# A change to a kernel

A Trainium2 kernel in Tile for eight cores. Each change is traced through the code before it is run; then its result is given, and at the end why.

## The inputs

From the reference program:

~~~python
kernel_name = 'mk_adaln_d1_jaxref_r8_9ca452'
_drawn_inputs = setup_float32
def setup_float32(seed: int=0):
    np.random.seed(seed)
    _w = jnp.asarray
    def _L0_attn_setup():
        import jax, jax.numpy as jnp
        import numpy as np
        B, T, C, H = (2, 256, 128, 16)
        D_K = C // H
        key = jax.random.key(0)
        kx, kq, kk, kv, ko = jax.random.split(key, 5)
        std_qkv = (2.0 / (C + H * D_K)) ** 0.5
        std_o = (2.0 / (H * D_K + C)) ** 0.5
        return {'x': jax.random.normal(kx, (B, T, C), dtype=jnp.float32), 'Q': jax.random.normal(kq, (C, H, D_K), dtype=jnp.float32) * std_qkv, 'K': jax.random.normal(kk, (C, H, D_K), dtype=jnp.float32) * std_qkv, 'V': jax.random.normal(kv, (C, H, D_K), dtype=jnp.float32) * std_qkv, 'O': jax.random.normal(ko, (H * D_K, C), dtype=jnp.float32) * std_o}
    _L0_attn_in = _L0_attn_setup()
    def _L0_ffn_setup():
        import jax, jax.numpy as jnp
        import numpy as np
        E = 8
        K = 2
        CAP_FACTOR = 1.0
        key = jax.random.key(0)
        ks = jax.random.split(key, 5)
        B, T, C, H = (4, 256, 128, 512)
        x = jax.random.normal(ks[0], (B, T, C), dtype=jnp.float32)
        Wr = jax.random.normal(ks[1], (C, E), dtype=jnp.float32) * 0.02
        br = jnp.zeros((E,), jnp.float32)
        W1 = jax.random.normal(ks[2], (E, C, H), dtype=jnp.float32) * 0.02
        b1 = jnp.zeros((E, H), jnp.float32)
        W2 = jax.random.normal(ks[3], (E, H, C), dtype=jnp.float32) * 0.02
        b2 = jnp.zeros((E, C), jnp.float32)
        return {'x': x, 'Wr': Wr, 'br': br, 'W1': W1, 'b1': b1, 'W2': W2, 'b2': b2}
    _L0_ffn_in = _L0_ffn_setup()
    _L0_c = _w((lambda *s: np.random.randn(*s).astype(np.float32) * 0.05)(8, 128))
    _L0_wmod = _w((lambda *s: np.random.randn(*s).astype(np.float32) * 0.05)(128, 6 * 128) * 128 ** (-0.5))
    _d = {'L0_attn_x': _L0_attn_in['x'], 'L0_attn_Q': _L0_attn_in['Q'], 'L0_attn_K': _L0_attn_in['K'], 'L0_attn_V': _L0_attn_in['V'], 'L0_attn_O': _L0_attn_in['O'], 'L0_ffn_Wr': _L0_ffn_in['Wr'], 'L0_ffn_br': _L0_ffn_in['br'], 'L0_ffn_W1': _L0_ffn_in['W1'], 'L0_ffn_b1': _L0_ffn_in['b1'], 'L0_ffn_W2': _L0_ffn_in['W2'], 'L0_ffn_b2': _L0_ffn_in['b2'], 'L0_c': _L0_c, 'L0_wmod': _L0_wmod}
    _x0 = _d['L0_attn_x']
    _d['L0_attn_x'] = jax.random.normal(jax.random.fold_in(jax.random.key(0), 1), (8, 512, 128), dtype=_x0.dtype)
    del _x0
    return _d
def setup_float32(seed=0):
    import zlib
    import numpy as np
    out = dict(_drawn_inputs(seed))
    spreads = {'L0_ffn_br': (0.0, 0.498), 'L0_ffn_b1': (0.0, 0.8), 'L0_ffn_b2': (0.0, 0.588)}
    factors = {'L0_ffn_Wr': 4.224, 'L0_ffn_W1': 7.452, 'L0_ffn_W2': 6.787}
    for name, (base, spread) in spreads.items():
        noise = np.random.default_rng([zlib.crc32(name.encode()), seed]).standard_normal(out[name].shape)
        drawn = base * np.exp(spread * noise) if base else spread * noise
        out[name] = jnp.asarray(drawn.astype(out[name].dtype))
    for name, factor in factors.items():
        out[name] = (out[name] * factor).astype(out[name].dtype)
    return out
def setup_inputs():
    return {k: jnp.asarray(v).astype(jnp.bfloat16) for k, v in setup_float32(0).items()}
~~~

## The kernel

This version passes the check below. Lines that stand in the diff are not repeated here, as marked.

~~~python
from concourse import mybir
import concourse.bass as bass
F32 = mybir.dt.float32
BF = mybir.dt.bfloat16
FH = mybir.dt.float16
I32 = mybir.dt.int32
U32 = mybir.dt.uint32
AF = mybir.ActivationFunctionType
ALU = mybir.AluOpType
AX = mybir.AxisListType
ENG = mybir.EngineType
B, T, C, H, D, E, HID = 8, 512, 128, 16, 8, 8, 512
CAP = 1024
NTB = T // 128
SCALE = 8.0 ** 0.5
ALLC = [list(range(8))]
WARM0 = 10
KEEP = 0
def input_shard_spec():
    b = ("core_a", "core_b", "hbm")
    return {"L0_attn_x": (b, None, None), "L0_c": (b, None)}
def bc(ap, axis, n):
    a = ap.unsqueeze(axis)
    shp = list(a.shape)
    shp[axis] = n
    return a.to_broadcast(shp)
def ix(t, i):
    n = len(t.shape) - 2
    names = " ".join("abcd"[:n])
    if isinstance(i, int):
        return t[:, i] if n == 1 else t[:, i].rearrange("p %s -> p (%s)" % (names, names))
    return t[:, bass.ds(i, 1)].rearrange("p o %s -> p (o %s)" % (names, names))
def kernel(tc, ins, outs):
    nc = tc.nc
    out = outs[0]
    sb_cm = tc.sbuf_pool(name="cst", bufs=1)
    wk_cm = tc.sbuf_pool(name="wk", bufs=2)
    pp_cm = tc.sbuf_pool(name="pp", bufs=6)
    psS_cm = tc.psum_pool(name="psS", bufs=3)
    psO_cm = tc.psum_pool(name="psO", bufs=1)
    psM_cm = tc.psum_pool(name="psM", bufs=1)
    with sb_cm as cst, wk_cm as wk, pp_cm as pp, psS_cm as psS, psO_cm as psO, psM_cm as psM:
        man = tc.manual_schedule(engines={ENG.PE, ENG.Activation, ENG.DVE, ENG.Pool})
        man.__enter__()
        def ct(shape, dt, name):
            return cst.tile(shape, dt, name=name)
        def mt(name="m", dt=F32):
            return psM.tile([128, 512], dt, name=name, tag="m")
        def st2(name="s"):
            return psS.tile([128, 2, 512], F32, name=name, tag="s")
        x_sb = ct([128, NTB, C], BF, "x_sb")
        xv = ins["L0_attn_x"][0, :, :].rearrange("(n p) c -> p n c", p=128)
        c_sb = ct([128, 1], BF, "c_sb")
        wmod = ct([128, 6 * C], BF, "wmod")
        q_w = ct([128, C], BF, "q_w")
        k_w = ct([128, C], BF, "k_w")
        v_w = ct([128, C], BF, "v_w")
        o_w = ct([128, C], BF, "o_w")
        nc.sync.dma_start(out=x_sb[:, 0:2], in_=xv[:, 0:2])
        nc.scalar.dma_start(out=c_sb[:], in_=ins["L0_c"][:, :].rearrange("o c -> c o"))
        nc.sync.dma_start(out=x_sb[:, 2:4], in_=xv[:, 2:4])
        nc.scalar.dma_start(out=wmod[:], in_=ins["L0_wmod"][:, :])
        nc.sync.dma_start(out=k_w[:], in_=ins["L0_attn_K"][:, :, :].rearrange("c h d -> c (h d)"))
        nc.sync.dma_start(out=q_w[:], in_=ins["L0_attn_Q"][:, :, :].rearrange("c h d -> c (h d)"))
        nc.sync.dma_start(out=v_w[:], in_=ins["L0_attn_V"][:, :, :].rearrange("c h d -> c (h d)"))
        nc.sync.dma_start(out=o_w[:], in_=ins["L0_attn_O"][:, :])
        wr_sb = ct([128, E], BF, "wr_sb")
        nc.sync.dma_start(out=wr_sb[:], in_=ins["L0_ffn_Wr"][:, :])
        br_sb = ct([128, E], BF, "br_sb")
        nc.sync.dma_start(out=br_sb[:], in_=ins["L0_ffn_br"][:].unsqueeze(0).to_broadcast([128, E]))
        w1 = ct([128, E, HID], BF, "w1")
        w2 = ct([128, E, 4, C], BF, "w2")
        b1r = ct([98, E, 128], BF, "b1r")
# ... lines 74 to 85 stand in the diff
        wq16 = ct([128, 4, 4, 32], FH, "wq16")
        wv16 = ct([128, C], FH, "wv16")
        zer = ct([128, 512], BF, "zer")
        ex = ct([128, 1], F32, "ex")
        sc2 = ct([128, 2], BF, "sc2")
        one4 = ct([128, 4], F32, "one4")
        modc = ct([128, 4], F32, "modc")
        mv1 = ct([128, NTB, 2], F32, "mv1")
        rs1 = ct([128, NTB], F32, "rs1")
        h1T = ct([128, T], FH, "h1T")
        qT = ct([128, 4, T], FH, "qT")
        kT = ct([128, 4, T], FH, "kT")
# ... lines 98 to 103 stand in the diff
        V.memset(one4[:], 0.0)
        V.memset(one4[:, 1:4:2], 1.0)
# ... lines 106 to 116 stand in the diff
            V.bn_stats(sts[tb][:], x_sb[:, tb, :])
        def aggr(tb):
            V.bn_aggr(mv1[:, tb, :], sts[tb][:])
        def eps(a):
            t = slice(2 * a, 2 * a + 2)
            V.tensor_scalar(rs1[:, t], mv1[:, t, 1], 1e-5, None, ALU.add)
            G.tensor_tensor(rs1[:, t], rs1[:, t], mhalf[:, t], ALU.pow)
        stat(0)
        stat(1)
        aggr(0)
        aggr(1)
        eps(0)
        V.tensor_scalar(ex[:], ex[:], 1.0, None, ALU.add)
        stat(2)
        V.reciprocal(ex[:], ex[:])
        stat(3)
        V.tensor_tensor(sc2[:, 0:1], ex[:], c_sb[:], ALU.mult)
        aggr(2)
        aggr(3)
        V.scalar_tensor_tensor(sc2[:, 1:2], ex[:], c_sb[:], sc2[:, 0:1], ALU.mult, ALU.subtract)
        eps(1)
        cols = {0: 0, 1: 1, 3: 2, 4: 3}
        for j, s in cols.items():
# ... lines 140 to 145 stand in the diff
        norm(0)
        norm(1)
        V.tensor_tensor(modc[:], mps[:, 0:4], one4[:], ALU.add)
        norm(2)
# ... lines 150 to 157 stand in the diff
                nc.tensor.matmul(ps[:, g // 2, (g % 2) * 256:(g % 2) * 256 + 256], w[:, g].rearrange("p a b -> p (a b)"),
                                 h1T[:, a * 256:(a + 1) * 256], start=True, stop=True)
            o = dst[:, :, a * 256:(a + 1) * 256]
            i = ps[:].rearrange("p a (b t) -> p (a b) t", b=2)
            if eng == "act":
                nc.scalar.copy(o, i)
            else:
                V.tensor_copy(o, i)
        def vproj(a):
            ps = mt("vp")
            for i in range(2):
                tb = 2 * a + i
                nc.tensor.matmul(ps[:, i * 128:(i + 1) * 128], h1T[:, tb * 128:(tb + 1) * 128], wv16[:], start=True, stop=True)
# ... lines 171 to 232 stand in the diff
        mx = ct([128, NTB, 8], F32, "mx")
        mi = ct([128, NTB, 8], U32, "mi")
        chk = ct([128, NTB, H + 1], F32, "chk")
        pairs = []
        for tb in range(NTB):
            nu = tb + 1
            seq = [(g, zb) for g in range(4) for zb in range(nu)]
            for ch in range(nu):
                pairs.append((tb, seq[4 * ch:4 * ch + 4], ch == 0, ch == nu - 1))
        ptiles = {}
        otile = {}
        def emit_s(p):
            tb, ub, first, last = pairs[p]
            ss = [st2() for _ in range(2)]
            for i, (g, zb) in enumerate(ub):
                for hh in range(4):
                    r = slice(32 * hh, 32 * hh + D)
                    nc.tensor.matmul(ss[hh // 2][:, hh % 2, i * 128:(i + 1) * 128], kT[r, g, zb * 128:(zb + 1) * 128],
                                     qT[r, g, tb * 128:(tb + 1) * 128], start=True, stop=True)
            dg = [i for i, (g, zb) in enumerate(ub) if zb == tb]
            for k in range(2):
                pt = pp.tile([128, 2, 512], BF, name="pt", tag="p")
                nc.scalar.activation(pt[:], ss[k][:], AF.Exp, scale=SCALE)
                stp = (dg[1] - dg[0]) if len(dg) > 1 else 1
                d = pt[:].rearrange("p j (u t) -> p j u t", u=4)[:, :, dg[0]:dg[-1] + 1:stp, :]
                if tb == 0 and k == 1:
                    nc.vector.tensor_tensor(d, d, triz[:].unsqueeze(1).unsqueeze(1).to_broadcast([128, 2, 4, 128]), ALU.mult)
                else:
                    nc.gpsimd.affine_select(out=d, in_=d, pattern=[[0, 2], [0, len(dg)], [1, 128]], compare_op=ALU.is_ge, fill=0.0, base=0, channel_multiplier=-1)
                ptiles[p, k] = pt
        def emit_pv(p):
            tb, ub, first, last = pairs[p]
            if first:
                otile[tb] = psO.tile([128, 512], F32, name="o_ps", tag="o")
                nc.tensor.matmul(otile[tb][:], zer[:, 0:128], zer[:], start=True, stop=False)
            o = otile[tb]
            for _ in range(KEEP):
                nc.tensor.matmul(o[:, 144:512], zer[:, 0:128], zer[:, 0:368], start=False, stop=False)
            for k in range(2):
                pt = ptiles[p, k]
                for j in range(2):
                    for i, (g, zb) in enumerate(ub):
                        h = 4 * g + 2 * k + j
                        nc.tensor.matmul(o[:, h * 9:h * 9 + 9], pt[:, j, i * 128:(i + 1) * 128], va[:, zb, h, :], start=False,
                                         stop=(last and k == 1 and j == 1 and i == len(ub) - 1))
        def normalize(tb, ov, chk_):
            nc.vector.reciprocal(ix(chk_, tb)[:, 0:H], ov[:, :, 8])
            on = wk.tile([128, H, D], F32, name="on", tag="on")
            nc.vector.tensor_tensor(on[:], ov[:, :, 0:8], bc(ix(chk_, tb)[:, 0:H], 2, D), ALU.mult)
            return on
        def post(tb, on):
            yield
            tp = mt("otp")
            nc.tensor.transpose(tp[:, 0:128], on[:].rearrange("p h d -> p (h d)"), identf[:])
            oT = wk.tile([128, 128], FH, name="oT", tag="oT")
            nc.vector.tensor_copy(oT[:], tp[:, 0:128])
            yield
            ap = mt("ap")
            nc.tensor.matmul(ap[:, 0:128], oT[:], o16[:], start=True, stop=True)
            nc.vector.tensor_tensor(ix(x2, tb), ap[:, 0:128], ix(x_sb, tb), ALU.add)
            st = wk.tile([128, 6], F32, name="st", tag="st")
            nc.vector.bn_stats(st[:], ix(x2, tb))
            mv = wk.tile([128, 2], F32, name="mv", tag="mv")
            nc.vector.bn_aggr(mv[:], st[:])
            ve = wk.tile([128, 1], F32, name="ve", tag="ve")
            nc.vector.tensor_scalar(ve[:], mv[:, 1:2], 1e-5, None, ALU.add)
            rs = ix(chk, tb)[:, H:H + 1]
            nc.gpsimd.tensor_tensor(rs, ve[:], mhalf[:, 0:1], ALU.pow)
            n = wk.tile([128, C], F32, name="n", tag="n")
            nc.vector.tensor_scalar(n[:], ix(x2, tb), mv[:, 0:1], rs, ALU.subtract, ALU.mult)
            yield
            tp = mt("tp2")
            nc.tensor.transpose(tp[:, 0:128], n[:], identf[:])
            h2f = wk.tile([128, 128], F32, name="h2f", tag="h2f")
            nc.vector.tensor_scalar(h2f[:], tp[:, 0:128], cbp, sbp, ALU.mult, ALU.add)
            nc.gpsimd.tensor_copy(ix(h2T, tb), h2f[:])
            yield
            lp = mt("lp")
            nc.tensor.matmul(lp[:, 0:E], h2f[:], wrf[:], start=True, stop=True)
            nc.vector.tensor_tensor(ix(lg, tb), lp[:, 0:E], br_sb[:], ALU.add)
            nc.vector.max(ix(mx, tb), ix(lg, tb))
            nc.vector.max_index(ix(mi, tb), ix(mx, tb), ix(lg, tb))
# ... lines 315 to 320 stand in the diff
                nc.tensor.matmul(z[:, j, :], ix(b1r, e)[r], ind[r, :], start=True, stop=False)
        def w1_main(z, a, e, hid):
            we = ix(w1, e)
            for hb in range(4):
                nc.tensor.matmul(z[:, hb // 2, (hb % 2) * 256:(hb % 2) * 256 + 256], we[:, hb * 128:(hb + 1) * 128],
                                 h2T[:, 2 * a:2 * a + 2, :].rearrange("p a t -> p (a t)"), start=False, stop=(hb % 2 == 1))
            nc.scalar.activation(hid[:].rearrange("p a t -> p (a t)"), z[:].rearrange("p a t -> p (a t)"), AF.Gelu)
        def w1_unit(z, i, a, e, hid):
            w1_bias(z, i, e)
            w1_main(z, a, e, hid)
        def w2_unit(y, hid, e):
            we = ix(w2, e)
            for t2 in range(2):
                for hb in range(4):
                    nc.tensor.matmul(y[:, t2 * 128:(t2 + 1) * 128], hid[:, hb, t2 * 128:(t2 + 1) * 128], we[:, hb * 128:(hb + 1) * 128],
                                     start=(hb == 0), stop=(hb == 3))
        def emit_w1(q):
            us = units[2 * q:2 * q + 2]
            zs = [st2("z") for _ in us]
# ... lines 340 to 367 stand in the diff
                emit_s(p)
            else:
                emit_w1(0)
            slot(p, 0)
            emit_pv(p - 1)
            tb, _, _, last = pairs[p - 1]
            if last:
                on = normalize(tb, otile[tb][:, 0:144].rearrange("p (h e) -> p h e", e=9), chk)
                gens[tb] = post(tb, on)
                next(gens[tb])
            slot(p, 1)
            slot(p, 2)
        g3 = gens[3]
        emit_w1(1)
        next(g3)
        emit_w2(0, to_sbuf, (0,))
        next(g3)
        emit_w2(0, to_sbuf, (1,))
        emit_w1(2)
        next(g3)
        emit_w2(1, to_sbuf, (0,))
# ... lines 389 to 394 stand in the diff
        nc.vector.scalar_tensor_tensor(ok[:], chf, 1e30, ok[:], ALU.is_le, ALU.mult)
        bad = ct([128, 1], F32, "bad")
        nc.vector.tensor_reduce(bad[:], ok[:], AX.X, ALU.add)
        badb = ct([128, 1], BF, "badb")
        nc.vector.tensor_scalar(badb[:], bad[:], NTB * (H + 1) - 0.5, None, ALU.is_lt)
        fps = mt("fps")
        nc.tensor.matmul(fps[0:1, 0:1], badb[:], ones[:, 0:1], start=True, stop=True)
# ... lines 402 to 407 stand in the diff
            oall = ct([128, NTB * H, D + 1], F32, "oall")
            cmask = ct([128, 896], F32, "cmask")
            nc.vector.memset(cmask[:], 0.0)
            nc.gpsimd.affine_select(out=cmask[:], in_=cmask[:], pattern=[[-1, 896]], compare_op=ALU.is_ge, fill=-1e37, base=384, channel_multiplier=1)
            qf = ct([128, T], F32, "qf")
            kf = ct([128, T], F32, "kf")
            with tc.For_i(0, 4, 1) as g:
                for w, f in ((wk16, kf), (wq16, qf)):
                    ps = st2("kqf")
                    nc.tensor.matmul(ps[:, 0, :], w[:, bass.ds(g, 1)].rearrange("p o a b -> p (o a b)"), h1T[:], start=True, stop=True)
                    nc.vector.tensor_copy(f[:], ps[:, 0, :])
                with tc.For_i(0, NTB, 1) as tb:
                    qs = wk.tile([128, 128], F32, name="qs", tag="qs")
                    nc.vector.tensor_copy(qs[:], qf[:, bass.ds(tb * 128, 128)])
                    for hh in range(4):
                        r = slice(32 * hh, 32 * hh + D)
                        s = st2("sf")
                        nc.tensor.matmul(s[:, 0, :], qs[r, :], kf[r, :], start=True, stop=True)
                        sm = wk.tile([128, T], F32, name="sm", tag="sm")
                        nc.vector.tensor_tensor(sm[:], s[:, 0, :], cmask[:, bass.ds(384 - tb * 128, T)], ALU.add)
                        nb = wk.tile([128, 1], F32, name="nb", tag="nb")
                        nc.vector.tensor_reduce(nb[:], sm[:], AX.X, ALU.max)
                        nc.vector.tensor_scalar(nb[:], nb[:], -SCALE, None, ALU.mult)
                        pf = wk.tile([128, T], BF, name="pf", tag="pf")
                        nc.scalar.activation(pf[:], sm[:], AF.Exp, scale=SCALE, bias=nb[:])
                        tp = mt("ptp", BF)
                        for zb in range(NTB):
                            nc.tensor.transpose(tp[:, zb * 128:(zb + 1) * 128], pf[:, zb * 128:(zb + 1) * 128], identb[:])
                        pT = wk.tile([128, T], BF, name="pT", tag="pT")
                        nc.vector.tensor_copy(pT[:], tp[:])
                        o = psO.tile([128, 512], F32, name="of", tag="o")
                        for zb in range(NTB):
                            nc.tensor.matmul(o[:, 0:9], pT[:, zb * 128:(zb + 1) * 128],
                                             va[:, zb, bass.ds(g * 4 + hh, 1), :].rearrange("p o e -> p (o e)"), start=(zb == 0), stop=(zb == NTB - 1))
                        nc.vector.tensor_copy(oall[:, bass.ds(tb * H + g * 4 + hh, 1), :].rearrange("p o e -> p (o e)"), o[:, 0:9])
            with tc.For_i(0, NTB, 1) as tb:
                ov = oall[:, bass.ds(tb * H, H), :]
                for _ in post(tb, normalize(tb, ov, chk)):
                    pass
            b1c = ct([128, E, 4], BF, "b1c")
            nc.sync.dma_start(out=b1c[:], in_=ins["L0_ffn_b1"][:, :].rearrange("e (r p) -> p e r", p=128), allow_slow_non_contiguous=True)
            b1f = ct([128, E * 4], F32, "b1f")
            nc.vector.tensor_copy(b1f[:], b1c[:].rearrange("p e r -> p (e r)"))
            with tc.For_i(0, E, 1) as e:
                z = st2("zf")
                hid = pp.tile([128, 4, 256], BF, name="hidf", tag="p")
                we = ix(w1, e)
                for hb in range(4):
                    zz = z[:, hb // 2, (hb % 2) * 256:(hb % 2) * 256 + 256]
                    nc.tensor.matmul(zz, we[:, hb * 128:(hb + 1) * 128], h2T[:, 0:2, :].rearrange("p a t -> p (a t)"), start=True, stop=True)
                    nc.scalar.activation(hid[:, hb, :], zz, AF.Gelu, bias=b1f[:, bass.ds(e * 4 + hb, 1)])
# ... lines 459 to 505 stand in the diff
        nc.vector.tensor_reduce(pre[:], pm_[:].rearrange("p r e -> p e r"), AX.X, ALU.add)
        rk = ct([128, NTB, E], F32, "rk")
        nc.vector.tensor_tensor(rk[:], rk0[:], bc(pre[:], 1, NTB), ALU.add)
        wt = ct([128, NTB, E], F32, "wt")
        nc.vector.scalar_tensor_tensor(wt[:].rearrange("p t e -> p (t e)"), rk[:].rearrange("p t e -> p (t e)"), float(CAP),
# ... lines 511 to 516 stand in the diff
            wtT = ct([32, 2, 128], BF, "wtT")
            nc.vector.tensor_copy(wtT[:, 0, :], wtp[0:32, 0:128])
            nc.vector.tensor_tensor(wtT[:, 1, :], wtp[0:32, 0:128], wtT[:, 0, :], ALU.subtract)
            bps = mt("bps")
# ... lines 521 to 530 stand in the diff
            nc.vector.tensor_tensor(res[:, t, :], acc[:, t, :], x2[:, t, :], ALU.add)
            every = ct([128, 8, 2 * C], BF, "every%d" % a)
            with tc.collective(replica_groups=ALLC, shared_outs=[every[:]], sems=1) as cc:
                (recv,) = cc.sems
                inc = cc.remote_dma_broadcast_einops(every[:], res[:, t, :].rearrange("p t c -> p (t c)"), remote_sem=recv, repeat="R p f -> S p R f")
                cc.wait_inc(recv, inc, acquire=[every[:]])
# ... lines 537 to 550 stand in the diff
        man.__exit__(None, None, None)
~~~

## The check

Each version is built for the chip and then run in the instruction-level simulator with its race detector on. The run must end, and the outputs must be finite and agree with the reference within bounds. A version can fail by a data race, a semaphore race, a deadlock, NaN or inf, wrong values, a read of memory that it has not written, or a refusal by the build. The simulator fills memory that was never written with NaN and refuses most reads of bytes that still belong to an earlier tile. Tile gives a tile its slot at its first write; tiles of one tag take their slots in the order in which the code first writes them, while other ready work may be reordered; a deadlock over slots is found when the kernel is built. The race detector takes semaphore waits and drains, with what follows from them, as order. Queue order serves between TensorE's matmuls and transposes, except in the row-tile case below; on another engine it does not order a compute instruction's write after an earlier compute instruction's read, whatever the distance. It also counts as data races, when nothing orders them, two engines on one PSUM bank and 32-partition quadrant, reads included; two matmuls from different row tiles of one tiling mode into one bank and quadrant; and two Pool instructions in which different Q7 cores both read or both write the same 16 partitions, the cores being counted from each operand's start partition. A wait on an engine's compute instruction covers its earlier compute instructions. Most reads of SBUF or PSUM bytes last written under another tensor's name are refused, padding included.

## Change 1, to the kernel above

~~~diff
--- before.py
+++ after.py
@@ -74,12 +74,15 @@
         b2d = ct([32, NTB, C], BF, "b2d")
         b1v = ins["L0_ffn_b1"][:, :].rearrange("e (r p) -> r e p", p=128)
         def late_loads():
+            for p0 in (32, 64, 96):
+                nc.sync.dma_start(out=ind[p0:p0 + 2, :], in_=ind[0:2, :])
+            for tb in range(NTB):
+                nc.sync.dma_start(out=b2d[tb * 8:(tb + 1) * 8, tb, :], in_=ins["L0_ffn_b2"][:, :])
             for i in range(4):
                 nc.sync.dma_start(out=b1r[32 * i:32 * i + 2], in_=b1v[2 * (i % 2):2 * (i % 2) + 2, :, :])
             for e0 in range(0, E, 4):
                 nc.sync.dma_start(out=w1[:, e0:e0 + 4, :], in_=ins["L0_ffn_W1"][e0:e0 + 4, :, :].rearrange("e c h -> c e h"))
                 nc.sync.dma_start(out=w2[:, e0:e0 + 4], in_=ins["L0_ffn_W2"][e0:e0 + 4, :, :].rearrange("e (r p) c -> p e r c", p=128))
-        late_loads()
         mhalf = ct([128, NTB], F32, "mhalf")
         identf = ct([128, 128], F32, "identf")
         wk16 = ct([128, 4, 4, 32], FH, "wk16")
@@ -98,6 +101,31 @@
         va = ct([128, NTB, H, D + 1], BF, "va")
         mps = psO.tile([128, 512], F32, name="mps", tag="o")
         V, G = nc.vector, nc.gpsimd
+        ones = ct([128, 128], BF, "ones")
+        triu = ct([128, 128], BF, "triu")
+        triz = ct([128, 128], BF, "triz")
+        identb = ct([128, 128], BF, "identb")
+        ind = ct([98, 512], BF, "ind")
+        ebase = ct([128, NTB], F32, "ebase")
+        iot8 = ct([128, E], F32, "iot8")
+        steps = ct([128, 16, E], F32, "steps")
+        rmask = ct([128, 8, E], F32, "rmask")
+        def constants():
+            V.memset(ones[:], 1.0)
+            V.memset(ind[:], 1.0)
+            V.memset(ebase[:], 2.718281828459045)
+            V.memset(steps[:, 0:8, :], 1.0)
+            V.memset(steps[:, 8:16, :], 0.0)
+            V.memset(b2d[:], 0.0)
+            G.affine_select(out=triz[:], in_=ones[:], pattern=[[1, 128]], compare_op=ALU.is_ge, fill=0.0, base=0, channel_multiplier=-1)
+            G.affine_select(out=triu[:], in_=ones[:], pattern=[[1, 128]], compare_op=ALU.is_gt, fill=0.0, base=0, channel_multiplier=-1)
+            G.affine_select(out=ind[0:2, :], in_=ind[0:2, :], pattern=[[1, 512]], compare_op=ALU.is_ge, fill=0.0, base=0, channel_multiplier=-256)
+            G.affine_select(out=ind[0:2, :], in_=ind[0:2, :], pattern=[[-1, 512]], compare_op=ALU.is_ge, fill=0.0, base=255, channel_multiplier=256)
+        def constants_late():
+            G.iota(iot8[:], pattern=[[1, E]], base=0, channel_multiplier=0, allow_small_or_imprecise_dtypes=True)
+            pid = G.partition_id()
+            G.tensor_copy(rmask[:], steps[:, bass.ds(8 - pid, 8), :])
+            G.tensor_copy(identb[:], identf[:])
         V.memset(zer[:], 0.0)
         G.memset(identf[:], 1.0)
         V.memset(mhalf[:], -0.5)
@@ -106,11 +134,13 @@
         G.affine_select(out=identf[:], in_=identf[:], pattern=[[1, 128]], compare_op=ALU.is_equal, fill=0.0, base=0, channel_multiplier=-1)
         V.memset(wk16[:], 0.0)
         V.memset(wq16[:], 0.0)
+        constants()
         for i in range(WARM0):
             nc.tensor.matmul(mps[:], zer[:, 0:128], zer[:], start=True, stop=True)
         nc.scalar.activation(ex[:], c_sb[:], AF.Exp, scale=-1.0)
         nc.scalar.copy(wk16[:, :, :, 0:D], k_w[:].rearrange("p (g h d) -> p g h d", g=4, h=4))
         nc.scalar.copy(wq16[:, :, :, 0:D], q_w[:].rearrange("p (g h d) -> p g h d", g=4, h=4))
+        late_loads()
         sts = [ct([128, 6], F32, "st1_%d" % i) for i in range(NTB)]
         ns = [ct([128, C], F32, "n1_%d" % i) for i in range(NTB)]
         def stat(tb):
@@ -140,6 +170,30 @@
             for i in range(2):
                 nc.tensor.matmul(mps[:, s:s + 1], wmod[:, j * C:(j + 1) * C], sc2[:, i:i + 1], start=(i == 0), stop=(i == 1))
         sap, cap_, sbp, cbp = (modc[:, i:i + 1] for i in range(4))
+        gab = ct([128, 2, C], F32, "gab")
+        o16 = ct([128, C], FH, "o16")
+        wrf = ct([128, E], F32, "wrf")
+        def gate_rows_pe():
+            gps = mt("gps")
+            for s, j in enumerate((2, 5)):
+                for i in range(2):
+                    nc.tensor.matmul(gps[:, s * C:(s + 1) * C], sc2[:, i:i + 1].to_broadcast([128, 128]),
+                                     wmod[:, j * C:(j + 1) * C], start=(i == 0), stop=(i == 1))
+            graw = ct([128, 2 * C], F32, "graw")
+            V.tensor_copy(graw[:], gps[:, 0:256])
+            return graw
+        def gate_rows(graw):
+            gsg = ct([128, 2, C], F32, "gsg")
+            gab2 = ct([128, 2 * C], F32, "gab2")
+            gfl = gab[:].rearrange("p a c -> p (a c)")
+            gsf = gsg[:].rearrange("p a c -> p (a c)")
+            G.tensor_scalar(gsf, graw[:], 0.0, 2.0, ALU.is_ge, ALU.mult)
+            G.tensor_scalar(gsf, gsf, -1.0, None, ALU.add)
+            G.tensor_tensor(gab2[:], graw[:], gsf, ALU.mult)
+            G.tensor_scalar(gab2[:], gab2[:], 0.25, None, ALU.max)
+            G.tensor_tensor(gfl, gab2[:], gsf, ALU.mult)
+            G.tensor_tensor(o16[:], o_w[:], gab[:, 0, :], ALU.mult)
+            G.tensor_copy(wrf[:], wr_sb[:])
         def norm(tb):
             V.tensor_scalar(ns[tb][:], x_sb[:, tb, :], mv1[:, tb, 0:1], rs1[:, tb:tb + 1], ALU.subtract, ALU.mult)
         tp1 = st2("tp1")
@@ -150,8 +204,9 @@
         norm(3)
         for tb in range(NTB):
             nc.tensor.transpose(tp1[:, tb // 2, (tb % 2) * 128:(tb % 2) * 128 + 128], ns[tb][:], identf[:])
-        for a in range(2):
-            V.tensor_scalar(h1T[:, a * 256:(a + 1) * 256], tp1[:, a, 0:256], cap_, sap, ALU.mult, ALU.add)
+        V.tensor_scalar(h1T[:, 0:256], tp1[:, 0, 0:256], cap_, sap, ALU.mult, ALU.add)
+        graw = gate_rows_pe()
+        nc.scalar.activation(h1T[:, 256:512], tp1[:, 1, 0:256], AF.Identity, scale=cap_, bias=sap)
         def proj(a, w, dst, eng):
             ps = st2("kq")
             for g in range(4):
@@ -171,62 +226,12 @@
             V.tensor_copy(va[:, 2 * a:2 * a + 2, :, 0:D], ps[:, 0:256].rearrange("p (a h d) -> p a h d", a=2, h=H))
         G.tensor_copy(wv16[:], v_w[:])
         G.memset(va[:], 1.0)
+        gate_rows(graw)
+        constants_late()
         proj(0, wk16, kT, "act")
         proj(0, wq16, qT, "dve")
         proj(1, wk16, kT, "act")
         proj(1, wq16, qT, "dve")
-        man.__exit__(None, None, None)
-        man = tc.manual_schedule(engines={ENG.PE, ENG.Activation})
-        man.__enter__()
-        gab = ct([128, 2, C], F32, "gab")
-        o16 = ct([128, C], FH, "o16")
-        wrf = ct([128, E], F32, "wrf")
-        def gate_rows():
-            gps = mt("gps")
-            for s, j in enumerate((2, 5)):
-                for i in range(2):
-                    nc.tensor.matmul(gps[:, s * C:(s + 1) * C], sc2[:, i:i + 1].to_broadcast([128, 128]),
-                                     wmod[:, j * C:(j + 1) * C], start=(i == 0), stop=(i == 1))
-            gsg = ct([128, 2, C], F32, "gsg")
-            gfl = gab[:].rearrange("p a c -> p (a c)")
-            gsf = gsg[:].rearrange("p a c -> p (a c)")
-            graw = ct([128, 2 * C], F32, "graw")
-            V.tensor_copy(graw[:], gps[:, 0:256])
-            V.tensor_scalar(gsf, graw[:], 0.0, 2.0, ALU.is_ge, ALU.mult)
-            V.tensor_scalar(gfl, graw[:], -1.0, 0.25, ALU.mult, ALU.max)
-            V.scalar_tensor_tensor(gfl, graw[:], 0.25, gfl, ALU.max, ALU.max)
-            V.scalar_tensor_tensor(gfl, gsf, -1.0, gfl, ALU.add, ALU.mult)
-            V.tensor_tensor(o16[:], o_w[:], gab[:, 0, :], ALU.mult)
-            V.tensor_copy(wrf[:], wr_sb[:])
-        ones = ct([128, 128], BF, "ones")
-        triu = ct([128, 128], BF, "triu")
-        triz = ct([128, 128], BF, "triz")
-        identb = ct([128, 128], BF, "identb")
-        ind = ct([98, 512], BF, "ind")
-        ebase = ct([128, NTB], F32, "ebase")
-        iot8 = ct([128, E], F32, "iot8")
-        steps = ct([128, 16, E], F32, "steps")
-        rmask = ct([128, 8, E], F32, "rmask")
-        def constants_early():
-            V.memset(ones[:], 1.0)
-            G.affine_select(out=triz[:], in_=ones[:], pattern=[[1, 128]], compare_op=ALU.is_ge, fill=0.0, base=0, channel_multiplier=-1)
-        def constants():
-            V.memset(ebase[:], 2.718281828459045)
-            V.memset(ind[:], 1.0)
-            G.affine_select(out=triu[:], in_=ones[:], pattern=[[1, 128]], compare_op=ALU.is_gt, fill=0.0, base=0, channel_multiplier=-1)
-            G.affine_select(out=ind[0:2, :], in_=ind[0:2, :], pattern=[[1, 512]], compare_op=ALU.is_ge, fill=0.0, base=0, channel_multiplier=-256)
-            G.affine_select(out=ind[0:2, :], in_=ind[0:2, :], pattern=[[-1, 512]], compare_op=ALU.is_ge, fill=0.0, base=255, channel_multiplier=256)
-            for p0 in (32, 64, 96):
-                nc.sync.dma_start(out=ind[p0:p0 + 2, :], in_=ind[0:2, :])
-            G.iota(iot8[:], pattern=[[1, E]], base=0, channel_multiplier=0, allow_small_or_imprecise_dtypes=True)
-            V.memset(steps[:, 0:8, :], 1.0)
-            V.memset(steps[:, 8:16, :], 0.0)
-            V.memset(b2d[:], 0.0)
-            for tb in range(NTB):
-                nc.sync.dma_start(out=b2d[tb * 8:(tb + 1) * 8, tb, :], in_=ins["L0_ffn_b2"][:, :])
-            pid = V.partition_id()
-            V.tensor_copy(rmask[:], steps[:, bass.ds(8 - pid, 8), :])
-            V.tensor_copy(identb[:], identf[:])
         x2 = ct([128, NTB, C], F32, "x2")
         h2T = ct([128, NTB, 128], BF, "h2T")
         lg = ct([128, NTB, E], F32, "lg")
@@ -315,6 +320,7 @@
         ysb = ct([128, 2, E, 2, C], F32, "ysb")
         units = [(a, e) for a in range(2) for e in range(E)]
         hids = {}
+        hid4 = [ct([128, 4, 256], BF, "hid4_%d" % i) for i in range(2)]
         def w1_bias(z, i, e):
             for j in range(2):
                 r = slice(64 * i + 32 * j, 64 * i + 32 * j + 2)
@@ -340,28 +346,31 @@
             for i, (a, e) in enumerate(us):
                 w1_bias(zs[i], i, e)
             for i, (a, e) in enumerate(us):
-                hid = pp.tile([128, 4, 256], BF, name="hid", tag="p")
+                hid = hid4[i] if q == 4 else pp.tile([128, 4, 256], BF, name="hid", tag="p")
                 w1_main(zs[i], a, e, hid)
                 hids[a, e] = hid
+        ytiles = {}
         def emit_w2(q, sink, which=(0, 1)):
             for i in which:
                 a, e = units[2 * q + i]
-                y = psO.tile([128, 512], F32, name="y", tag="o") if i == 0 else mt("y")
-                w2_unit(y, hids[a, e], e)
-                sink(a, e, y)
+                if i == 0:
+                    ytiles[q] = psO.tile([128, 512], F32, name="y", tag="o") if q < 5 or q % 2 == 0 else mt("y")
+                w2_unit(ytiles[q][:, i * 256:(i + 1) * 256], hids[a, e], e)
+            if which[-1] == 1:
+                sink(a, e - 1, ytiles[q])
         def to_sbuf(a, e, y):
-            nc.vector.tensor_copy(ysb[:, a, e].rearrange("p t c -> p (t c)"), y[:, 0:256])
+            nc.vector.tensor_copy(ysb[:, a, e:e + 2].rearrange("p e t c -> p (e t c)"), y[:])
         gens = {}
-        slots = {(2, 0): 0, (2, 1): 0, (4, 0): 0, (4, 1): 0, (5, 0): 1, (5, 1): 1, (7, 0): 1, (7, 1): 1, (7, 2): 2, (8, 1): 2, (10, 0): 2, (10, 1): 2}
+        slots = {(2, 0): 0, (2, 1): 0, (4, 1): 0, (5, 0): 0, (5, 1): 1, (6, 0): 1, (7, 0): 2, (7, 1): 1, (8, 0): 1, (8, 1): 2, (10, 0): 2, (10, 1): 2}
         def slot(p, i):
             if (p, i) in slots:
                 next(gens[slots[p, i]], 0)
-        constants_early()
         emit_s(0)
         vproj(0)
         vproj(1)
-        gate_rows()
-        constants()
+        man.__exit__(None, None, None)
+        man = tc.manual_schedule(engines={ENG.PE, ENG.Activation})
+        man.__enter__()
         np_ = len(pairs)
         for p in range(1, np_ + 1):
             if p < np_:
@@ -389,6 +398,40 @@
         next(g3, 0)
         emit_w2(1, to_sbuf, (1,))
         emit_w1(3)
+        mif = ct([128, NTB, 2], F32, "mif")
+        s1 = ct([128, NTB, E], F32, "s1")
+        s2 = ct([128, NTB, E], F32, "s2")
+        sel = ct([128, NTB, E], BF, "sel")
+        cnt = ct([128, E], F32, "cnt")
+        rk0 = ct([128, NTB, E], F32, "rk0")
+        rw = ct([128, NTB, E], F32, "rw")
+        dd = ct([128, NTB], F32, "dd")
+        ee = ct([128, NTB], F32, "ee")
+        g1 = ct([128, NTB], F32, "g1")
+        g2 = ct([128, NTB], F32, "g2")
+        def route_local():
+            iob = bc(iot8[:], 1, NTB)
+            nc.vector.tensor_tensor(dd[:], mx[:, :, 1], mx[:, :, 0], ALU.subtract)
+            nc.gpsimd.tensor_tensor(ee[:], ebase[:], dd[:], ALU.pow)
+            nc.vector.tensor_copy(mif[:], mi[:, :, 0:2])
+            nc.vector.tensor_tensor(s1[:], iob, bc(mif[:, :, 0], 2, E), ALU.is_equal)
+            nc.vector.tensor_tensor(s2[:], iob, bc(mif[:, :, 1], 2, E), ALU.is_equal)
+            nc.vector.tensor_tensor(sel[:], s1[:], s2[:], ALU.add)
+            rps = mt("rps")
+            for tb in range(NTB):
+                for t2 in range(tb):
+                    nc.tensor.matmul(rps[:, tb * E:(tb + 1) * E], ones[:], sel[:, t2, :], start=(t2 == 0), stop=False)
+                nc.tensor.matmul(rps[:, tb * E:(tb + 1) * E], triu[:], sel[:, tb, :], start=(tb == 0), stop=True)
+            for tb in range(NTB):
+                nc.tensor.matmul(rps[:, 32:32 + E], ones[:], sel[:, tb, :], start=(tb == 0), stop=(tb == NTB - 1))
+            nc.vector.tensor_copy(cnt[:], rps[:, 32:32 + E])
+            nc.vector.tensor_copy(rk0[:], rps[:, 0:32].rearrange("p (t e) -> p t e", e=E))
+            nc.vector.tensor_scalar(g1[:], ee[:], 1.0, None, ALU.add)
+            nc.vector.reciprocal(g1[:], g1[:])
+            nc.vector.tensor_tensor(g2[:], ee[:], g1[:], ALU.mult)
+            nc.vector.tensor_tensor(s1[:], s1[:], bc(g1[:], 2, E), ALU.mult)
+            nc.vector.tensor_tensor(s2[:], s2[:], bc(g2[:], 2, E), ALU.mult)
+            nc.vector.tensor_tensor(rw[:], s1[:], s2[:], ALU.add)
         ok = ct([128, NTB * (H + 1)], F32, "ok")
         chf = chk[:].rearrange("p a b -> p (a b)")
         nc.vector.tensor_scalar(ok[:], chf, 1e-35, None, ALU.is_ge)
@@ -402,6 +445,8 @@
         flag = ct([1, 1], I32, "flag")
         nc.vector.tensor_copy(flag[:], fps[0:1, 0:1])
         emit_w2(2, to_sbuf)
+        route_local()
+        emit_w1(4)
         emit_w2(3, to_sbuf)
         fv = nc.values_load(flag[0:1, 0:1], min_val=0, max_val=128)
         def safe_path():
@@ -459,47 +504,15 @@
                 y = mt("yf")
                 w2_unit(y, hid, e)
                 nc.vector.tensor_copy(ix(ysb[:, 0], e), y[:, 0:256])
+            emit_w1(4)
+            route_local()
         with tc.If(fv > 0):
             safe_path()
-        mif = ct([128, NTB, 2], F32, "mif")
-        nc.vector.tensor_copy(mif[:], mi[:, :, 0:2])
-        s1 = ct([128, NTB, E], F32, "s1")
-        s2 = ct([128, NTB, E], F32, "s2")
-        iob = bc(iot8[:], 1, NTB)
-        nc.vector.tensor_tensor(s1[:], iob, bc(mif[:, :, 0], 2, E), ALU.is_equal)
-        nc.vector.tensor_tensor(s2[:], iob, bc(mif[:, :, 1], 2, E), ALU.is_equal)
-        sel = ct([128, NTB, E], BF, "sel")
-        nc.vector.tensor_tensor(sel[:], s1[:], s2[:], ALU.add)
-        cps = mt("cps")
-        for tb in range(NTB):
-            nc.tensor.matmul(cps[:, 0:E], ones[:], sel[:, tb, :], start=(tb == 0), stop=(tb == NTB - 1))
-        cnt = ct([128, E], F32, "cnt")
-        nc.vector.tensor_copy(cnt[:], cps[:, 0:E])
         allc = ct([128, 8, E], F32, "allc")
         with tc.collective(replica_groups=ALLC, shared_outs=[allc[:]], sems=1) as cc:
             (recv,) = cc.sems
             inc = cc.remote_dma_broadcast_einops(allc[:], cnt[:], remote_sem=recv, repeat="R p f -> S p R f")
             cc.wait_inc(recv, inc, acquire=[allc[:]])
-        rps = mt("rps")
-        for tb in range(NTB):
-            for t2 in range(tb):
-                nc.tensor.matmul(rps[:, tb * E:(tb + 1) * E], ones[:], sel[:, t2, :], start=(t2 == 0), stop=False)
-            nc.tensor.matmul(rps[:, tb * E:(tb + 1) * E], triu[:], sel[:, tb, :], start=(tb == 0), stop=True)
-        rk0 = ct([128, NTB, E], F32, "rk0")
-        nc.vector.tensor_copy(rk0[:], rps[:, 0:32].rearrange("p (t e) -> p t e", e=E))
-        dd = ct([128, NTB], F32, "dd")
-        nc.vector.tensor_tensor(dd[:], mx[:, :, 1], mx[:, :, 0], ALU.subtract)
-        ee = ct([128, NTB], F32, "ee")
-        nc.gpsimd.tensor_tensor(ee[:], ebase[:], dd[:], ALU.pow)
-        g1 = ct([128, NTB], F32, "g1")
-        nc.vector.tensor_scalar(g1[:], ee[:], 1.0, None, ALU.add)
-        nc.vector.reciprocal(g1[:], g1[:])
-        g2 = ct([128, NTB], F32, "g2")
-        nc.vector.tensor_tensor(g2[:], ee[:], g1[:], ALU.mult)
-        nc.vector.tensor_tensor(s1[:], s1[:], bc(g1[:], 2, E), ALU.mult)
-        nc.vector.tensor_tensor(s2[:], s2[:], bc(g2[:], 2, E), ALU.mult)
-        rw = ct([128, NTB, E], F32, "rw")
-        nc.vector.tensor_tensor(rw[:], s1[:], s2[:], ALU.add)
         pm_ = ct([128, 8, E], F32, "pm_")
         nc.vector.tensor_tensor(pm_[:], allc[:], rmask[:], ALU.mult)
         pre = ct([128, E], F32, "pre")
@@ -511,6 +524,7 @@
                                        rw[:].rearrange("p t e -> p (t e)"), ALU.is_lt, ALU.mult)
         acc = ct([128, NTB, C], F32, "acc")
         res = ct([128, NTB, C], BF, "res")
+        ys = []
         def b2_seed():
             wtp = mt("wtp")
             nc.tensor.transpose(wtp[0:32, 0:128], wt[:].rearrange("p t e -> p (t e)"), identf[:])
@@ -521,10 +535,20 @@
             for i in range(2):
                 nc.tensor.matmul(bps[:], wtT[:, i, :], b2d[:].rearrange("k t c -> k (t c)"), start=(i == 0), stop=(i == 1))
             nc.vector.tensor_copy(acc[:].rearrange("p t c -> p (t c)"), bps[:])
-        def combine(a, e, src):
-            for t2 in range(2):
-                tb = 2 * a + t2
-                nc.vector.scalar_tensor_tensor(acc[:, tb, :], src[:, t2 * 128:(t2 + 1) * 128], wt[:, tb, e:e + 1], acc[:, tb, :], ALU.mult, ALU.add)
+        def combine_pool(tb):
+            m = ct([128, E, C], F32, "cpm")
+            G.tensor_tensor(m[:], ysb[:, 0, :, tb, :], bc(wt[:, tb, :], 2, C), ALU.mult)
+            n = E // 2
+            while n:
+                G.tensor_tensor(m[:, 0:n], m[:, 0:n], m[:, n:2 * n], ALU.add)
+                n //= 2
+            G.tensor_tensor(acc[:, tb, :], acc[:, tb, :], m[:, 0, :], ALU.add)
+        def combine(a, e0, src, t2s=(0, 1)):
+            for e in (e0, e0 + 1):
+                for t2 in t2s:
+                    tb = 2 * a + t2
+                    o = (e - e0) * 256 + t2 * 128
+                    V.scalar_tensor_tensor(acc[:, tb, :], src[:, o:o + 128], wt[:, tb, e:e + 1], acc[:, tb, :], ALU.mult, ALU.add)
         def finish(a):
             t = slice(2 * a, 2 * a + 2)
             nc.vector.tensor_tensor(acc[:, t, :], acc[:, t, :], bc(gab[:, 1, :], 1, 2), ALU.mult)
@@ -537,14 +561,17 @@
             ov = out[:, :, :].rearrange("b (n p) c -> p b n c", p=128)
             for t2 in range(2):
                 nc.sync.dma_start(out=ov[:, :, 2 * a + t2, :], in_=every[:, :, t2 * 128:(t2 + 1) * 128])
-        emit_w1(4)
+        emit_w1(5)
+        emit_w2(4, lambda a, e, y: ys.append((a, e, y)))
         b2_seed()
-        for e in range(E):
-            combine(0, e, ysb[:, 0, e].rearrange("p t c -> p (t c)"))
-        for q in range(5, 8):
+        combine(*ys[0])
+        combine_pool(0)
+        for e in range(0, E, 2):
+            combine(0, e, ysb[:, 0, e:e + 2].rearrange("p e t c -> p (e t c)"), (1,))
+        for q in range(6, 8):
             emit_w1(q)
             emit_w2(q - 1, combine)
-            if q == 5:
+            if q == 6:
                 finish(0)
         emit_w2(7, combine)
         finish(1)
~~~

### Trace

**Step 1. Hunks in order.**
- `late_loads` gains the `ind` replication DMAs and the `b2d` loads. It is now called after `constants()`.
- Constant tiles are declared early. `constants()` runs on DVE/Pool; `constants_late()` puts `iot8`, `rmask`, `identb` on Pool.
- `gate_rows` splits into PE plus a `graw` copy (tag "m") and Pool arithmetic with new `gab2`.
- The second half of `h1T` moves to ScalarE.
- The first manual region now extends over `emit_s(0)` and both `vproj`.
- `hid4` (2 × 2 KiB) serves q=4. `emit_w2` puts two experts in one bank, tag "o" or "m".
- `slots` is renumbered. `route_local` and `emit_w1(4)` run before the flag branch and again in `safe_path`.
- `combine_pool` adds `cpm` (4 KiB); `combine` takes pairs.

**Step 2. Constants before the DMAs.** Does a DMA read `ind[0:2]` or fill `b2d` too early? `constants()` issues `V.memset(ind[:], 1.0)`, both `affine_select` calls on `ind[0:2, :]`, and `V.memset(b2d[:], 0.0)`. `late_loads()` follows in the code, so Tile records read-after-write and write-after-write edges. `ind` is a closure name bound before the call. Nothing on Pool up to there needs a later sync DMA, so the sync queue's wait closes no cycle. All 98 rows of `ind` are written under its own name. The Pool operands start at partition 0, so Q7 ownership agrees.

**Step 3. Pool constants.** `rmask` takes `steps[:, bass.ds(8 - pid, 8), :]`, now with `pid = G.partition_id()` and a Pool copy, so register and reader share an engine. For pid 0 the slice is 8..15, for pid 7 it is 1..8, both inside 16. `steps` is written by DVE in `constants()`, `identf` earlier on Pool. All are SBUF operands.

**Step 4. Gate arithmetic.** For g=-0.1: `gsf` = 0, then -1; `gab2` = 0.1, raised to 0.25; the product is -0.25. The old code gave max(0.1, 0.25) times -1, the same. For g=0.5 both give 0.5. Only DVE reads `gps`; Pool reads the SBUF copy `graw`, which respects the Trainium skill's ban on GpSimd touching PSUM. `o16` and `wrf` are then written on Pool before `post` reads them.

**Step 5. `h1T` split.** ScalarE computes `scale*in + bias` with `cap_` and `sap`, the multiply and add that DVE did. It reads `tp1[:, 1]`, DVE reads `tp1[:, 0]`: a [128,2,512] F32 tile has these in different 2 KiB banks, so the two reads do not collide. ScalarE depends on the transposes into bank 1 through Tile.

**Step 6. The longer manual region.** Can fixed DVE and Pool order hang? DVE: `norm(3)`, first half of `h1T`, `graw` copy, projection copies, the `triz` multiply, two `va` copies. PE: transposes, gate matmuls, projections, scores, `vproj`. Each DVE entry needs only work emitted before it. `vproj(1)` reuses tag "m" after the copy of `vproj(0)`, which precedes it on DVE. Pool's `affine_select` on `pt` stands after `constants_late`, which needs only earlier results. The emission order is a valid topological order.

**Step 7. Slots.** Pairs per token block are 1, 2, 3, 4, so generators appear at p=1, 3, 6, 10. Block 0 advances at (2,0),(2,1),(4,1),(5,0); block 1 at (5,1),(6,0),(7,1),(8,0); block 2 at (7,0),(8,1),(10,0),(10,1). Each has four advances after creation, matching the four stages after the first `yield`. `emit_w1(0)` at p=10 reads `h2T` blocks 0 and 1, finished by (5,0) and (8,0). Two-slot tags: `n` of block 1 is read at (7,1), while block 2 writes its own at (8,1). Each "m" tile is written and evacuated within one stage.

**Step 8. Paired `emit_w2`.** Does the second expert's `start=True` damage the first? The Trainium skill's PSUM page says `first_mm` clears bits over the bank but not data. Expert 0's groups in columns 0:256 are complete before expert 1 starts in 256:512, so they are never accumulated again. The evacuation comes after both. For `which=(0,)` no sink runs; for `(1,)` the last `e` is odd and `e - 1` is right: q=0 gives 0, q=3 gives 6. `ysb[:, a, e:e + 2]` holds 2·2·128 = 512 elements, equal to `y[:]`.

**Step 9. Tags "o" and "m".** q=0..4 use "o"; q=5 "m", q=6 "o", q=7 "m". Between the halves of q=0 and q=1 only `next(g3)` and `emit_w1` run, using "m" and "s". The q=4 tile holds "o" until `combine(*ys[0])`; meanwhile `b2_seed` uses "m". q=6 takes "o" only after that combine. For q=5, `bps` has already been copied out. No slot cycle appears.

**Step 10. Early routing and `hid4`.** `g3` has its first advance, three printed `next(g3)` and one `next(g3, 0)`, so `mx`, `mi` and `h2T` are complete before `route_local`. `rps` spans 40 columns; groups run one after another, and the count group at 32:40 starts after the ranks are finished. If the flag is set, `safe_path` rewrites `h2T`, `mi` and `mx` and repeats both calls into the same tiles, so either path leaves valid data. `hid4` lies in `cst`, so no rotating slot is crossed by the branch. `pp` has six slots: `emit_w1(2)` follows the readers of q=0, and q=5 follows the readers of q=3.

**Step 11. Combine.** `combine_pool(0)` multiplies `ysb[:, 0, :, 0, :]`, shape [128,8,128], by `wt` broadcast to the same shape. The tree runs n=4, 2, 1 and then adds into `acc[:, 0, :]`. DVE covers tb=1 with `(1,)`; q=4..7 cover tb=2,3. Every term counts once. `finish(0)` at q=6 reads both engines' writes behind Tile's semaphores. Block 1 of the output waits for q=7.

**Step 12. Leftovers.** New SBUF is about 9 KiB per partition, with printed tiles far below 208 KiB. Lines 340, 389 to 394 and 537 to 550 are partly unseen; the diff's context supplies the calls used above.

**Step 13. Weighing.** No step ends in a failure. The riskiest new access is the shared y bank, closed by `sink` running only under `if which[-1] == 1` after both experts' groups finish. Next is the `hid4` rewrite in the branch, closed by the fixed tile and the repeated `emit_w1(4)`. The remaining doubt lies in the builder's handling of the Pool register slice inside the manual region. The forecast is a pass.

Verdict before the run: it passes the check (chance of passing: 79 in 100).

### Result

The version passed the check.

## Why change 1 passed

A near version deadlocked:

~~~text
concourse.bass_interp.DeadlockException: Deadlock detected!
Tile wtp_1372 (needed by I-1373, InstMatmult from kernel.py::525) is waiting for a slot of tag 'm' of pool 'psM' (bufs=1); all of that tag's slots are held by y_1355.
If the tiles on a line above must be live at the same time, raise bufs= for their tag or give some of them another tag.
Core 0, ins I-1375, InstTensorCopy from kernel.py::527 deadlocked waiting for instruction I-1373, InstMatmult from kernel.py::525 to complete in instruction I-1375
Core 0, ins I-1376, InstTensorTensor from kernel.py::528 deadlocked waiting for instruction I-1375, InstTensorCopy from kernel.py::527 to complete in instruction I-1376
[cut]
~~~

From that version to this one (the hunks that bear on the fault; 9 others are left out):

~~~diff
--- before.py
+++ after.py
@@ -347,5 +355,5 @@
                 a, e = units[2 * q + i]
                 if i == 0:
-                    ytiles[q] = psO.tile([128, 512], F32, name="y", tag="o") if q < 4 or q % 2 else mt("y")
+                    ytiles[q] = psO.tile([128, 512], F32, name="y", tag="o") if q < 5 or q % 2 == 0 else mt("y")
                 w2_unit(ytiles[q][:, i * 256:(i + 1) * 256], hids[a, e], e)
             if which[-1] == 1:
@@ -531,10 +536,18 @@
                 nc.tensor.matmul(bps[:], wtT[:, i, :], b2d[:].rearrange("k t c -> k (t c)"), start=(i == 0), stop=(i == 1))
             nc.vector.tensor_copy(acc[:].rearrange("p t c -> p (t c)"), bps[:])
-        def combine(a, e0, src):
+        def combine_pool(tb):
+            m = ct([128, E, C], F32, "cpm")
+            G.tensor_tensor(m[:], ysb[:, 0, :, tb, :], bc(wt[:, tb, :], 2, C), ALU.mult)
+            n = E // 2
+            while n:
+                G.tensor_tensor(m[:, 0:n], m[:, 0:n], m[:, n:2 * n], ALU.add)
+                n //= 2
+            G.tensor_tensor(acc[:, tb, :], acc[:, tb, :], m[:, 0, :], ALU.add)
+        def combine(a, e0, src, t2s=(0, 1)):
             for e in (e0, e0 + 1):
-                for t2 in range(2):
+                for t2 in t2s:
                     tb = 2 * a + t2
                     o = (e - e0) * 256 + t2 * 128
-                    nc.vector.scalar_tensor_tensor(acc[:, tb, :], src[:, o:o + 128], wt[:, tb, e:e + 1], acc[:, tb, :], ALU.mult, ALU.add)
+                    V.scalar_tensor_tensor(acc[:, tb, :], src[:, o:o + 128], wt[:, tb, e:e + 1], acc[:, tb, :], ALU.mult, ALU.add)
         def finish(a):
             t = slice(2 * a, 2 * a + 2)
@@ -553,6 +566,7 @@
         b2_seed()
         combine(*ys[0])
+        combine_pool(0)
         for e in range(0, E, 2):
-            combine(0, e, ysb[:, 0, e:e + 2].rearrange("p e t c -> p (e t c)"))
+            combine(0, e, ysb[:, 0, e:e + 2].rearrange("p e t c -> p (e t c)"), (1,))
         for q in range(6, 8):
             emit_w1(q)
~~~

The place most likely to break is the single-slot PSUM tag "m". `psM` has `bufs=1`, and `emit_w2(4, lambda a, e, y: ys.append((a, e, y)))` leaves q=4's `y` unread until `combine(*ys[0])`. That call stands after `b2_seed()`, which takes "m" for `wtp` and `bps`. The combine also adds into `acc`, which `b2_seed` first writes by copying `bps`, so it cannot run earlier.

The line that keeps it right is `psO.tile([128, 512], F32, name="y", tag="o") if q < 5 or q % 2 == 0 else mt("y")`. It puts q=4 on "o", which `b2_seed` does not use.

The near version read `q < 4 or q % 2`, which gives "m" for q=4. Its message says `wtp_1372` waits for tag 'm' of 'psM' while `y_1355` holds the slot. With q=0..3 on "o" there, this is q=4's tile. Its reader needs `acc`, `acc` needs `bps`, and `bps` follows `wtp`: a cycle found at build.

The other q also fit. q=5 takes "m" after `bps` is copied, q=6 takes "o" after the first combine, and q=7 takes "m" after q=5's combine. The rule fits the message and the check's text: a tile takes its slot at its first write, and the slot stays held until the tile's last use is done, here the read in `combine(*ys[0])`.

On a chip. No chip run of this version is shown, and a pass in the simulator leaves that open.

The trace in hindsight. Step 9 decided it: "The q=4 tile holds "o" until `combine(*ys[0])`; meanwhile `b2_seed` uses "m"" is the separation that the near version lacked.

One detail of step 9 is false: "Between the halves of q=0 and q=1 only `next(g3)` and `emit_w1` run". The printed lines put only `next(g3)` between the halves of q=0 and only `next(g3, 0)` between those of q=1. `emit_w1(2)` stands after the second half of q=0. The conclusion stands.

The recounted figures hold, among them four advances per block, 40 `rps` columns and 9 KiB of new SBUF. Step 12 is false where it calls lines 340, 389 to 394 and 537 to 550 partly unseen: the diff's hunks print every one of those lines, and nothing in the trace's conclusions changes.

The pass settles, for the build and the simulator, step 13's doubt about the Pool register slice inside the manual region.

To carry over. When a change alternates PSUM tiles between single-slot tags, list for each tile which tag it holds until its last reader, and check that no tile needed to produce that reader's other operands takes the same tag in between.
